# A change to a kernel

A Trainium2 kernel in raw Bass. Each change is traced through the code before it is run; then its result is given, and at the end why.

## The inputs

From the reference program:

~~~python
kernel_name = 'mk_adj_resnorm_d2_adj_512_050c91'
_drawn_inputs = setup_inputs
def setup_inputs(seed: int = 0):
    np.random.seed(seed)
    _w = jnp.asarray
    def _rec_inputs():
        import jax
        import jax.numpy as jnp
        _gk = jax.random.key(seed)
        x = -0.0002928 + 1 * jax.random.normal(jax.random.fold_in(_gk, 1), (3327, 512), jnp.float32)
        _a = jax.random.bernoulli(jax.random.fold_in(_gk, 2), 0.00961827, (3327, 3327))
        _af = _a.astype(jnp.float32)
        adj = _af
        return x, adj
    x, adj = _rec_inputs()
    def _L0_gnn_setup():
        import jax, jax.numpy as jnp
        import numpy as np
        N = 8192
        D = 512
        L = 2
        NEG_SLOPE = 0.01
        def _gat_layer(x, W, adj):
            proj = x @ W
            Wh, Ws = jnp.split(proj, 2, axis=-1)
            scores = Wh @ Ws.T
            a = jax.nn.softmax(scores, axis=-1) * adj
            out = a @ Wh
            out = out + x
            return jax.nn.leaky_relu(out, NEG_SLOPE)
        key = jax.random.key(seed)
        k1, k2, k3 = jax.random.split(key, 3)
        inputs = jax.random.normal(k1, (N, D), dtype=jnp.float32)
        adj = jax.random.randint(k2, (N, N), 0, 2).astype(jnp.float32)
        W_stack = jax.random.normal(k3, (L, D, 2 * D), dtype=jnp.float32) * (1.0 / np.sqrt(D))
        return {'inputs': inputs, 'adj': adj, 'W_stack': W_stack}
    _L0_gnn_all = _L0_gnn_setup()
    _L0_gnn_in = {k: v for k, v in _L0_gnn_all.items() if k in ('W_stack', )}
    del _L0_gnn_all
    def _L1_gnn_setup():
        import jax, jax.numpy as jnp
        import numpy as np
        def _bin_sign(v):
            return jnp.sign(v)
        def _bin_sign_z(v):
            return jnp.maximum(jnp.sign(v), 0.0)
        key = jax.random.key(seed)
        k1, k2, k3 = jax.random.split(key, 3)
        N, D_IN, D_OUT = (8192, 512, 512)
        x = jax.random.normal(k1, (N, D_IN), dtype=jnp.float32)
        support = jax.random.uniform(k2, (N, N), dtype=jnp.float32)
        weight = jax.random.normal(k3, (D_OUT, D_IN), dtype=jnp.float32)
        return {'x': x, 'support': support, 'weight': weight}
    _L1_gnn_all = _L1_gnn_setup()
    _L1_gnn_in = {k: v for k, v in _L1_gnn_all.items() if k in ('weight', )}
    del _L1_gnn_all
    return {
        "x": x,
        "adj": adj,
        "L0_gnn_W_stack": _L0_gnn_in["W_stack"],
        "L1_gnn_weight": _L1_gnn_in["weight"],
    }
def setup_inputs(seed=0):
    import zlib
    import numpy as np
    out = dict(_drawn_inputs(seed))
    spreads = {}
    factors = {}
    for name, (base, spread) in spreads.items():
        noise = np.random.default_rng([zlib.crc32(name.encode()), seed]).standard_normal(out[name].shape)
        drawn = base * np.exp(spread * noise) if base else spread * noise
        out[name] = jnp.asarray(drawn.astype(out[name].dtype))
    for name, factor in factors.items():
        out[name] = (out[name] * factor).astype(out[name].dtype)
    return out
~~~

## The kernel

This version passes the check below. Parts that the changes do not touch are left out, as marked.

~~~python
import math
from contextlib import ExitStack
import concourse.bass as bass
from concourse import mybir
from concourse.alu_op_type import AluOpType as ALU
ACT = mybir.ActivationFunctionType
F32 = mybir.dt.float32
F32R = mybir.dt.float32r
F16 = mybir.dt.float16
BF16 = mybir.dt.bfloat16
U16 = mybir.dt.uint16
U32 = mybir.dt.uint32
AX_X = mybir.AxisListType.X
REDUCE_MAX = bass.bass_isa.ReduceOp.max
P = 128
HI, LO = 0, 1
# ... lines 17 to 20 left out
TOP = 2.0 ** 14
VALUE_TOP = 2.0 ** 12
LOWEST = -3.0e38
LEAST_BOUND = 1e-15
LOW_BITS = 0xFFFF
EXPONENT_BITS = 0x7F800000
# ... lines 27 to 60 left out
    def link(self, instruction):
        self.done += 1
        instruction.then_inc(self.sem, 1)
        self.engine.wait_ge(self.sem, self.base + self.done)
def build(nc, N, x, adj, adj_t, w_stack, weight, out):
    NP, D = x.shape
    T = NP // P
    DC = D // P
    J = T // 2
    LAYERS = w_stack.shape[0]
    assert T == 4 * WIDE + 2 and D == BANK
    with ExitStack() as whole:
        def sem(name):
            return whole.enter_context(nc.semaphore(name))
        def keep(name, shape, dt):
            return whole.enter_context(nc.sbuf_tensor(name, shape, dt))
        kept = {
            "scales": keep("scales", [P, LAYERS, 8], F32),
# ... lines 79 to 91 stand in the diff
            "adj_checked", "pad_zeroed", "weight_loaded", "negative_made", "signs_made", "signs_turned",
            "above", "bits_turned", "sign_products", "products_kept")}
        sems.update({name: [sem(f"{name}{r}") for r in range(count)] for name, count in (
            ("w_loaded", 4), ("x_loaded", 4), ("x_turned", 4), ("keys_turned", 2), ("adj_loaded", 3), ("row_loaded", 2),
            ("first_loaded", 2), ("stored", 2), ("products_stored", 2),
            ("project_chain", LAYERS), ("attend_chain", LAYERS), ("adj_cast", LAYERS))})
        sems["q_ready"] = [[sem(f"q_ready{b}{n}") for n in range(3)] for b in (0, 1)]
        sems["probs_ready"] = [[sem(f"probs_ready{b}{u}") for u in (0, 1)] for b in range(LAG)]
        dram = {
            "out": out, "x_first": x, "adj": adj, "adj_t": adj_t, "w_stack": w_stack, "weight": weight,
# ... lines 102 to 108 left out
        with ExitStack() as s:
            values_at = ceil_div(nc.sbuf_base, 32) * 32
            held = {
                "values": s.enter_context(nc.sbuf_tensor("values", [P, T, 2, D], F16)),
                "keys_t": s.enter_context(nc.sbuf_tensor("keys_t", [P, 2, 7, 2, 2 * WIDE * P], F16)),
# ... lines 114 to 116 left out
            def small(name, shape, dt):
                return s.enter_context(nc.sbuf_tensor(name, shape, dt))
            def at(offset, name, shape, dt):
                return nc.alloc_sbuf_tensor_at(name, shape, dt, offset=ARENA + offset)
            projects = [project(nc, sems, layer, dram, kept, held, small, at, T, DC, D) for layer in range(LAYERS)]
            held["products_r"] = nc.alloc_sbuf_tensor_at("products_r", [P, T, D], F32R, offset=values_at)
            signs = {}
            binary = binary_layer(nc, sem, sems, LAYERS, dram, kept, held, small, at, signs, T, DC, D)
            attends = [attend(nc, sems, layer, LAYERS, dram, kept, held, small, at, projects[layer],
# ... lines 126 to 128 left out
            with nc.Block() as block:
# ... lines 130 to 152 left out
                @block.tensor
                def _(pe):
                    for layer in range(LAYERS):
# ... lines 156 to 162 stand in the diff
WIDE = 6
LAG = 3
RING, X_RING, FILL = 4, 3, 5
# ... lines 166 to 173 left out
    return sum(len(cast_steps(layer, pair, layers, pairs)) for pair in range(pairs))
# ... lines 175 to 178 left out
    AT_X16, AT_X_T, AT_KB, AT_KB + 8192, AT_KB + 14336, AT_VB, AT_KEY_ROWS, AT_KEY_ROWS + 4096)
AT_PEAKS = AT_KEY_ROWS + 6144
AT_LAST_KEYS, AT_LAST_SUMS = AT_W16 + 8192, AT_W16 + 12288
# ... lines 182 to 188 stand in the diff
    x_in = dram["x_first"] if layer == 0 else dram["x_mid"]
    (w_loaded, w_seen, w_peak, w_peak_all, w_scale_ready, w_hi, w_split, squared, norm_peak, norm_all,
     row_scale_ready, evict_ready) = (
        sems[n] for n in ("w_loaded", "w_seen", "w_peak", "w_peak_all", "w_scale_ready", "w_hi", "w_split", "squared",
                          "norm_peak", "norm_all", "row_scale_ready", "evict_ready"))
    x_loaded, x_turned = sems["x_loaded"], sems["x_turned"]
    x_hi, x_lo, rows_made, rows_copied, keys_summed, queries_begun, queries_summed = (
        sems[n] for n in ("x_hi", "x_lo", "rows_made", "rows_copied", "keys_summed", "queries_begun",
                          "queries_summed"))
    keys_hi, keys_lo, values_hi, values_lo, sums_hi, sums_lo = (
        sems[n] for n in ("keys_hi", "keys_lo", "values_hi", "values_lo", "sums_hi", "sums_lo"))
    keys_turned, sums_stored = sems["keys_turned"], sems["sums_stored"]
    mixed, accumulated, scores_read, stored, adj_checked, masked = (
        sems[n] for n in ("mixed", "accumulated", "scores_read", "stored", "adj_checked", "masked"))
    W2 = w_stack.shape[2]
    H = D // 2
    J = T // 2
    PIECES = W2 * DC // D
    FIRST = 4
    LOADS_AHEAD = 11
    first_pair, first_tile = layer * J, layer * T
# ... lines 210 to 212 left out
    w16 = at(AT_W16, f"w16_p{layer}", [P, 2, DC, W2], F16)
    x16 = at(AT_X16, f"x16_p{layer}", [P, X_RING, 2, D], F16)
    x_t = at(AT_X_T, f"x_t_p{layer}", [P, RING, 2 * DC, P], F16)
# ... lines 216 to 220 left out
    last_key_rows = at(AT_LAST_KEYS, f"last_key_rows_p{layer}", [P, 2, 4 * H], F16)
    last_sum_rows = at(AT_LAST_SUMS, f"last_sum_rows_p{layer}", [P, 2, 4 * H], F16)
    x_t_last = keys_last[:].rearrange("p h c n -> p (h c n)").rearrange("p (t k n) -> p t k n", t=2, k=2 * DC)
# ... lines 224 to 229 stand in the diff
    pairs_in = x_in.rearrange("(j two p) d -> j p two d", p=P, two=2)
    if layer == 0:
        w_raw = keys_t[:].rearrange("p h b c n -> p (h b c n)")[:, 0:2 * DC * W2].bitcast(F32)
        w_raw = w_raw.rearrange("p (c n) -> p c n", n=W2)
    else:
        peak_row, w_peak_out, w_peak_in = dram["peak_row"], sems["w_peak_out"], sems["w_peak_in"]
        w_peaks = at(AT_PEAKS, f"w_peaks_p{layer}", [P, P], F32)
        w_piece = at(AT_W_PIECE, f"w_piece_p{layer}", [P, D], F32)
    chain = Chain(None, sems["project_chain"][layer])
    def landed_turn(t):
        g = first_tile + t
        return 16 * (g // RING + 1)
    def turn_sem(t):
        return x_turned[(first_tile + t) % RING]
    def load_sem(i):
        return x_loaded[(first_pair + i) % RING]
    def landed_load(i):
        return 16 * ((first_pair + i) // RING + 1)
# ... lines 248 to 260 stand in the diff
    def see_piece(dve, k):
# ... lines 262 to 275 stand in the diff
        for half in (HI, LO):
            sp.wait_ge(keys_turned[half], 16 * layer * (J - 1))
        sp.dma_start(w_peaks[:], peak_row.partition_broadcast(P)).then_inc(w_peak_in, 16)
# ... lines 279 to 297 stand in the diff
        c, cols = piece_of(k)
        dve.wait_ge(w_hi, 2 * DC + k + 1)
        dve.scalar_tensor_tensor(out=w16[:, LO, c, cols], in0=w_piece[:], scalar=scales[:, W_SCALE:W_SCALE + 1],
                                 in1=w16[:, HI, c, cols], op0=ALU.mult, op1=ALU.subtract).then_inc(w_split, 1)
    def top_over_root(dve, out, squared_norms, spare):
        bits = spare.bitcast(U32)
        chain.link(dve.tensor_scalar(spare, squared_norms, LEAST_BOUND * LEAST_BOUND, None, ALU.max))
        chain.link(dve.tensor_scalar(bits, bits, 24, None, ALU.logical_shift_right))
        chain.link(dve.tensor_scalar(bits, bits, -1.0, TOP_OVER_ROOT, ALU.mult, ALU.add))
        return dve.tensor_scalar(out.bitcast(U32), bits, 23, None, ALU.logical_shift_left)
    def scale_rows(dve, tiles):
        top_over_root(dve, row_scale[:, tiles], norms2[:, tiles], roots[:, 0, tiles]).then_inc(row_scale_ready, 1)
    def scale_early_rows(dve):
        scale_rows(dve, slice(0, early))
    def scale_layer(dve):
# ... lines 313 to 318 stand in the diff
        chain.link(dve.tensor_scalar(facts[:, 7:8], facts[:, 7:8], VALUE_TOP / TOP / math.sqrt(D), None, ALU.mult))
        chain.link(dve.tensor_tensor(scales[:, SCALE:SCALE + 1].bitcast(U32), facts[:, 7:8].bitcast(U32),
                                     exponent[:, 0:1], ALU.bitwise_and))
        chain.link(dve.reciprocal(facts[:, 8:9], scales[:, W_SCALE:W_SCALE + 1]))
# ... lines 323 to 329 stand in the diff
        chain.link(dve.tensor_scalar(scales[:, NEG_INV2:NEG_INV2 + 1],
                                     scales[:, KEY_SCALE_INV2:KEY_SCALE_INV2 + 1], -1.0, None, ALU.mult))
        chain.link(dve.tensor_scalar(scales[:, OUT_SCALE:OUT_SCALE + 1], facts[:, 10:11],
                                     1.0 / PROB_SCALE, None, ALU.mult))
# ... lines 334 to 345 left out
    def turned(t):
        return x_t_last[:, t - T + 2] if t >= T - 2 else x_t[:, t % RING]
    def keys_made(i):
        return kb[:, 0, 0:4] if i == last_pair else kb[:, i % 2, B11:]
    def cols_of(side):
        return slice(D, 2 * D) if side == 0 else slice(0, D)
    def row_bank(t, side):
        i, two = t // 2, t % 2
        return p_rows[:, 3 + 4 * side if i == last_pair else 4 * (i % 2) + 2 * two + side]
    def load_x(sp, i):
        if first_pair + i >= RING:
# ... lines 357 to 360 left out
            for u in (0, 1):
                sp.wait_ge(stored[u], 16 * (first_pair - J + i + 1))
        sp.dma_start(x_rows[:, 2 * i:2 * i + 2], pairs_in[i]).then_inc(load_sem(i), 16)
# ... lines 364 to 370 stand in the diff
        t = max(t for t in range(T) if t % X_RING == r)
        engine.wait_ge(turn_sem(t), landed_turn(t))
    def turn_keys(sp, i):
        if i < J - 1:
            for half, done in ((HI, keys_hi), (LO, keys_lo)):
                sp.wait_ge(done, first_pair + i + 1)
                sp.dma_start_transpose(
                    keys_t[:, half, :, :, i * P:(i + 1) * P].rearrange("p b c n -> p (b c) n"),
                    key_rows[:, half]).then_inc(keys_turned[half], 16)
        else:
            sp.wait_ge(rows_made, 2 * (first_tile + T))
            for half, done in ((HI, keys_hi), (LO, keys_lo)):
                sp.wait_ge(done, first_pair + i + 1)
                for two in (0, 1):
                    sp.dma_start_transpose(
                        keys_last[:, half, :, two * P:(two + 1) * P],
                        last_key_rows[:, half, two * D:(two + 1) * D]).then_inc(keys_turned[half], 16)
# ... lines 388 to 392 left out
    def x_hi_half(act, t):
        if t >= X_RING:
            act.wait_ge(turn_sem(t - X_RING), landed_turn(t - X_RING))
# ... lines 396 to 398 left out
        act.wait_ge(row_scale_ready, row_scales(t))
        act.wait_ge(load_sem(t // 2), landed_load(t // 2))
        act.activation(x16[:, t % X_RING, HI], x_rows[:, t], ACT.Copy,
                       scale=row_scale[:, t:t + 1]).then_inc(x_hi, 1)
    def x_lo_half(dve, t):
        dve.wait_ge(row_scale_ready, row_scales(t))
        dve.wait_ge(x_hi, first_tile + t + 1)
        dve.scalar_tensor_tensor(out=x16[:, t % X_RING, LO], in0=x_rows[:, t],
                                 scalar=row_scale[:, t:t + 1], in1=x16[:, t % X_RING, HI],
                                 op0=ALU.mult, op1=ALU.subtract).then_inc(x_lo, 1)
    def values_hi_half(act, i):
        act.wait_ge(x_lo, first_tile + 2 * i + 2)
        act.wait_ge(rows_copied, 4 * (first_pair + i + 1))
        act.activation(values[:, 2 * i:2 * i + 2, HI], va[i % 2][:].rearrange("p (t b) n -> p t (b n)", t=2),
                       ACT.Copy).then_inc(values_hi, 1)
    def values_lo_half(dve, i):
        dve.wait_ge(values_hi, first_pair + i + 1)
        dve.tensor_tensor(values[:, 2 * i:2 * i + 2, LO], va[i % 2][:].rearrange("p (t b) n -> p t (b n)", t=2),
                          values[:, 2 * i:2 * i + 2, HI], ALU.subtract).then_inc(values_lo, 1)
    def keys_hi_half(act, i):
        act.wait_ge(rows_copied, 4 * (first_pair + i) + 3)
# ... lines 420 to 422 left out
        if 1 <= i < last_pair:
            act.wait_ge(keys_turned[HI], 16 * (layer * (J + 1) + i))
            act.wait_ge(keys_lo, first_pair + i)
        act.activation(rows_of_keys(i)[:, HI, 0:used * H], keys_made(i).rearrange("p b n -> p (b n)"),
                       ACT.Copy).then_inc(keys_hi, 1)
    def keys_lo_half(dve, i):
        used = 4 if i == J - 1 else 7
        dve.wait_ge(keys_hi, first_pair + i + 1)
        if 1 <= i < last_pair:
            dve.wait_ge(keys_turned[LO], 16 * (layer * (J + 1) + i))
        dve.tensor_tensor(rows_of_keys(i)[:, LO, 0:used * H], keys_made(i).rearrange("p b n -> p (b n)"),
                          rows_of_keys(i)[:, HI, 0:used * H], ALU.subtract).then_inc(keys_lo, 1)
    def sums_hi_half(act, i):
# ... lines 436 to 439 left out
        act.activation(rows_of_sums(i)[:, HI], query_sums(i),
                       ACT.Copy).then_inc(sums_hi, 1)
    def sums_lo_half(dve, i):
        dve.wait_ge(sums_hi, first_pair + i + 1)
        dve.tensor_tensor(rows_of_sums(i)[:, LO], query_sums(i),
                          rows_of_sums(i)[:, HI], ALU.subtract).then_inc(sums_lo, 1)
    def begin_query_sums(dve, i):
        a = va[i % 2]
        dve.wait_ge(rows_copied, 4 * (first_pair + i + 1))
# ... lines 449 to 454 left out
    def end_query_sums(pool, i):
# ... lines 456 to 459 left out
            pool.wait_ge(sums_lo, first_pair + i)
        pool.tensor_tensor(query_sum(i, S2), query_sum(i, S1), a[:, A11], ALU.subtract).then_inc(queries_summed, 1)
        pool.wait_ge(queries_summed, done + 1)
# ... lines 463 to 469 stand in the diff
                act.wait_ge(keys_lo, first_pair + i - 1)
            into = kb[:, i % 2, B11:B22] if two == 0 else kb[:, i % 2, B12:B22 + 1:3]
            if i == last_pair:
                into = kb[:, 0, 2 * two:2 * two + 2]
        else:
            if i >= 2:
                act.wait_ge(queries_begun, 2 * (first_pair + i - 1))
                act.wait_ge(queries_summed, 2 * (first_pair + i - 1))
                act.wait_ge(values_lo, first_pair + i - 1)
            elif i == 0 and layer > 0:
# ... lines 480 to 486 stand in the diff
            pe.wait_ge(turn_sem(t), landed_turn(t))
            pe.wait_ge(rows_copied, 4 * (first_pair + last_pair - 1 + side) if t == T - 2
                       else 4 * (first_pair + last_pair) + 1 + side)
        for n, (xh, wh) in enumerate(((HI, HI), (HI, LO), (LO, HI))):
            last = pe.matmul(row_bank(t, side), turned(t)[:, xh * DC + c, :], w16[:, wh, c, cols_of(side)],
                             start=(c == 0 and n == 0), stop=(c == DC - 1 and n == 2))
        if c == DC - 1:
            last.then_inc(rows_made, 1)
# ... lines 495 to 502 stand in the diff
            turn_x(sp, 1)
            for i in range(3, LOADS_AHEAD):
# ... lines 505 to 509 left out
        for i in range(J):
            if 2 * i >= RING:
# ... lines 512 to 529 left out
    def pool_program(pool):
        def sum_keys(i):
            b = kb[:, i % 2]
            pool.wait_ge(rows_copied, 4 * (first_pair + i) + 3)
# ... lines 534 to 537 left out
            pool.tensor_tensor(b[:, T3], b[:, B22], b[:, B12], ALU.subtract).then_inc(keys_summed, 1)
            pool.wait_ge(keys_summed, done + 1)
            pool.tensor_tensor(b[:, T2], b[:, B22], b[:, T1], ALU.subtract).then_inc(keys_summed, 1)
# ... lines 541 to 547 stand in the diff
            sum_keys(i)
            end_query_sums(pool, i)
# ... lines 550 to 558 stand in the diff
            if n >= 8:
                act.wait_ge(squared, n - 7)
            act.activation(squares[:, n % 8], x_rows[:, t], ACT.Square,
                           accum_out=norms2[:, t:t + 1]).then_inc(squared, 1)
        if layer == 0:
            square_rows(0)
            square_rows(1)
            x_hi_half(act, 0)
# ... lines 567 to 576 stand in the diff
            x_hi_half(act, 3)
            for t in range(FIRST + 2, T, 2):
                square_rows(t)
            x_hi_half(act, 4)
        act.wait_ge(evict_ready, layer + 1)
# ... lines 582 to 590 left out
    def dve_program(dve):
        chain.engine = dve
        def square_rows(t):
            dve.wait_ge(load_sem(t // 2), landed_load(t // 2))
            chain.link(dve.tensor_tensor_reduce(dumped, x_rows[:, t], x_rows[:, t], 1.0, 0.0,
                                                ALU.mult, ALU.add, norms2[:, t:t + 1]))
        def lo_w(c, side):
# ... lines 598 to 625 stand in the diff
            for t in range(FIRST + 3, T, 2):
                square_rows(t)
            dve.wait_ge(squared, FIRST + (T - FIRST) // 2)
# ... lines 629 to 638 left out
    def pe_program(pe):
        def make_rows(t, side):
            i, two = t // 2, t % 2
            if i >= 2:
                pe.wait_ge(rows_copied, 4 * (first_pair + i - 2) + 2 * two + side + 1)
            elif layer > 0 and (two, side) == (1, 1):
                pe.wait_ge(accumulated, earlier_units - 1 + i)
# ... lines 646 to 652 stand in the diff
                for n, (xh, wh) in enumerate(((HI, HI), (HI, LO), (LO, HI))):
                    last = pe.matmul(out, x_t[:, t % RING, xh * DC + c, :], w16[:, wh, c, cols],
                                     start=(c == 0 and n == 0), stop=(c == DC - 1 and n == 2))
# ... lines 656 to 662 stand in the diff
    return {"pool": pool_program, "act": act_program, "dve": dve_program, "pe": pe_program, "sp": sp_program,
            "sp_tail": sp_tail, "turn_last_keys": turn_last_keys, "store_last_sums": store_last_sums,
            "sum_last_queries": sum_last_queries, "last_rows": last_rows, "copy_rows": copy_rows,
# ... lines 666 to 668 left out
            "load_piece": load_piece, "see_piece": see_piece, "peak_of_pieces": peak_of_pieces,
            "send_w_peak": send_w_peak, "fetch_w_peaks": fetch_w_peaks, "join_w_peaks": join_w_peaks, "scale_w": scale_w, "piece_hi": piece_hi, "piece_lo": piece_lo,
            "scale_early_rows": scale_early_rows, "load_x": load_x, "turn_x": turn_x, "x_hi_half": x_hi_half,
            "x_lo_half": x_lo_half, "pieces": PIECES, "chain": chain}
SET_A, SET_B, SET_E = 0, 1, 2
def attend(nc, sems, layer, layers, dram, kept, held, small, at, now, ahead, binary, signs, N, T, DC, D):
    norms2, var_eps, adj_low = (kept[n] for n in ("norms2", "var_eps", "adj_low"))
    scales = kept["scales"][:, layer]
# ... lines 677 to 682 left out
    (products_made, scores_copied, scores_read, shift_ready, drop_ready, drop_done, exp_done, masked, probs_hi,
     probs_split, mixed, accumulated, x_used, rows_done, adj_checked, pad_zeroed) = (
        sems[n] for n in ("products_made", "scores_copied", "scores_read", "shift_ready", "drop_ready", "drop_done",
                          "exp_done", "masked", "probs_hi", "probs_split", "mixed", "accumulated", "x_used",
                          "rows_done", "adj_checked", "pad_zeroed"))
    q_ready, adj_loaded, probs_ready = sems["q_ready"], sems["adj_loaded"], sems["probs_ready"]
    row_loaded, first_loaded, stored = (sems[n] for n in ("row_loaded", "first_loaded", "stored"))
    rows_made, rows_copied, queries_summed, keys_lo, values_lo, sums_lo, keys_turned, sums_stored = (
        sems[n] for n in ("rows_made", "rows_copied", "queries_summed", "keys_lo", "values_lo", "sums_lo",
                          "keys_turned", "sums_stored"))
    own, adj_cast = sems["attend_chain"][layer], sems["adj_cast"]
    products_stored = sems["products_stored"]
    if last_layer:
        weight_loaded, negative_made, signs_made, signs_turned = (
            sems[n] for n in ("weight_loaded", "negative_made", "signs_made", "signs_turned"))
        above, bits_turned, sign_products, products_kept = (
            sems[n] for n in ("above", "bits_turned", "sign_products", "products_kept"))
# ... lines 700 to 705 left out
    passes = ((HI, HI), (HI, LO), (LO, HI))
    pieces = ahead["pieces"] if ahead else 0
    piece_windows = {}
    for n in range(2 * pieces):
        piece_windows[STEPS * (1 + n // 2 + n // pieces) + (1, 4)[n % 2]] = n
# ... lines 711 to 771 left out
    peaks = small(f"peaks_a{layer}", [P, 2, 2, 3], F32)
    shift = small(f"shift_a{layer}", [P, 2, 2], F32)
    drop = small(f"drop_a{layer}", [P, 2, 2], F32)
    factor = small(f"factor_a{layer}", [P, LAG + 1, 2], F32)
    sums = small(f"sums_a{layer}", [P, LAG + 1, 2], F32)
    total = small(f"total_a{layer}", [P, 2], F32)
    r = small(f"r_a{layer}", [P, 4], F32)
    stats = small(f"stats_a{layer}", [P, 8], F32)
    waited = small(f"waited_a{layer}", [P, 1], F32)
    def slot(w):
        return (first_window + w) % 2
    def bank(w, name):
# ... lines 784 to 794 left out
    def turn_queries(sp, i, n):
# ... lines 796 to 805 left out
        rows, into = (
# ... lines 807 to 809 left out
        sp.dma_start_transpose(into, rows).then_inc(q_ready[b][n], 16)
    def turn_first_queries(sp, n):
        turn_queries(sp, 0, n)
    def sp_program(sp):
        def load_adj(w, u):
# ... lines 815 to 823 left out
            sp.dma_start(adj_rows[:, n % ADJ_RING, 0:width(w)],
                         adj[t * P:(t + 1) * P, at_col:at_col + width(w)]).then_inc(adj_loaded[n % ADJ_RING], 16)
# ... lines 826 to 835 left out
        def load_x(i):
# ... lines 837 to 839 left out
            for u in (0, 1):
# ... lines 841 to 845 left out
                sp.dma_start(x_rows[:, u], x_in[t * P:(t + 1) * P, :]).then_inc(row_loaded[u], 16)
# ... lines 847 to 865 left out
        for w in range(windows + STEPS + 2):
# ... lines 867 to 874 left out
            if ahead and piece_windows.get(w - 3, -1) == pieces - 1:
                ahead["send_w_peak"](sp)
            if ahead and piece_windows.get(w - 5, -1) == pieces - 1:
# ... lines 878 to 882 left out
            if w == 3:
                now["turn_last_keys"](sp)
                if last_layer:
                    sp.wait_ge(rows_made, 2 * T * layers)
# ... lines 887 to 923 left out
            else:
                for t, u in late_tiles(w, 4, 5):
                    store(t)
                if 0 <= w - windows < RING:
# ... lines 928 to 948 left out
    def pe_program(pe):
        def strassen(w, name, q_block, k_block, first):
            cols = slice(step_of(w) * 2 * P, (step_of(w) + 1) * 2 * P)
            for c in range(2):
                for n, (qh, kh) in enumerate(passes):
                    last = pe.matmul(bank(w, name), queries(pair_of(w), q_block, qh, c),
                                     keys_t[:, kh, k_block, c, cols],
# ... lines 956 to 958 left out
        def plain(w, name, u):
            for c in range(DC):
                for n, (qh, kh) in enumerate(passes):
                    last = pe.matmul(bank(w, name), queries(pair_of(w), (A11, A12, A21, A22)[2 * u + c // 2], qh, c % 2),
# ... lines 963 to 965 left out
        def mix(w, u, piece):
# ... lines 967 to 972 left out
            if piece == 0:
                if w >= 1:
                    pe.wait_ge(accumulated, through(w - 1, u))
                else:
                    pe.wait_ge(rows_copied, 4 * (first_pair + J) - 1 + u)
# ... lines 978 to 990 left out
        def keys_there(w):
            if pair_of(w) == 0:
                for half in (HI, LO):
                    pe.wait_ge(keys_turned[half], 16 * (layer * (J + 1) + (2 * step_of(w) + 2 if wide(w) else J + 1)))
        def rows_gone(w):
            if w < 2:
                pe.wait_ge(rows_copied, 4 * (first_pair + J - 2 + w))
# ... lines 998 to 1049 left out
    def act_program(act):
        def copy_scores(w, n):
# ... lines 1052 to 1057 left out
            act.activation(quarter(w, u, odd), as_quarter(bank(w, SET_A)), ACT.Copy).then_inc(scores_copied, 1)
        def exps(w):
# ... lines 1060 to 1062 left out
            for u in (0, 1):
                piece = row[:, slot(w), u, 0:valid(w)]
                act.activation(piece, piece, ACT.Exp, bias=shift[:, slot(w), u:u + 1],
                               scale=scales[:, KEY_SCALE_INV2:KEY_SCALE_INV2 + 1],
# ... lines 1067 to 1070 left out
        def halve(w, u):
# ... lines 1072 to 1078 left out
            act.activation(halves[:, n % HALF_RING, 0:width(w)], row[:, slot(w), u, 0:width(w)],
                           ACT.Copy, scale=PROB_SCALE).then_inc(probs_hi, 1)
        def keep_product(t):
            act.wait_ge(sign_products, t + 1)
            if t < binary["made_here"]:
                act.wait_ge(stored[t % 2], 16 * (first_pair + t // 2 + 1))
                act.activation(product_rows[:, t % 2], out_bank(1), ACT.Copy).then_inc(products_kept, 1)
            else:
                act.wait_ge(products_made, products_before(windows - STEPS + 2))
                act.activation(binary["home"](t), sign_bank(t).rearrange("p (two n) -> p two n", two=2),
                               ACT.Copy).then_inc(products_kept, 1)
        for w in range(windows + STEPS + 2):
# ... lines 1091 to 1117 left out
            if ahead and w == STEPS:
                for half in (HI, LO):
                    act.wait_ge(keys_turned[half], 16 * (layer + 1) * (J + 1))
                act.wait_ge(sums_stored, 16 * (first_pair + J))
            if ahead and pieces <= piece_windows.get(w - 1, -1):
                ahead["piece_hi"](act, piece_windows[w - 1] - pieces)
            if ahead and 0 <= w - windows < FILL:
                ahead["x_hi_half"](act, w - windows)
    def pool_program(pool):
        casts = sum(casts_of(before, layers, J) for before in range(layer))
        for w in range(windows):
# ... lines 1129 to 1132 left out
            for u in (0, 1):
                n = unit(w, u)
                pool.wait_ge(adj_loaded[n % ADJ_RING], 16 * (n // ADJ_RING + 1))
                pool.wait_ge(exp_done, n + 1)
                piece = row[:, slot(w), u, 0:width(w)]
                pool.tensor_tensor(piece, piece, adj_rows[:, n % ADJ_RING, 0:width(w)],
                                   ALU.mult).then_inc(masked, 1)
# ... lines 1140 to 1147 left out
    def dve_program(dve):
        chain = Chain(dve, own)
        if ahead:
            ahead["chain"].engine = dve
        def read_sum(w, u, odd, name):
            dve.tensor_tensor_reduce(quarter(w, u, odd), quarter(w, u, odd), as_quarter(bank(w, name)),
# ... lines 1154 to 1163 left out
        def read_rest(w):
            if wide(w):
                dve.wait_ge(products_made, products_before(w) + 6)
                dve.tensor_scalar(quarter(w, 1, 0), as_quarter(bank(w, SET_A)), 1.0, LOWEST, ALU.mult, ALU.max,
# ... lines 1168 to 1170 left out
            else:
                for u, name in ((0, SET_A), (1, SET_B)):
                    dve.wait_ge(products_made, products_before(w) + u + 1)
                    dve.tensor_scalar(row[:, slot(w), u, 0:valid(w)], bank(w, name)[:, 0:valid(w)],
                                      1.0, LOWEST, ALU.mult, ALU.max,
# ... lines 1176 to 1178 left out
        def make_shift(w):
# ... lines 1180 to 1182 left out
            chain.link(dve.reduce_max(peaks[:, 1 - b, :, 2], peaks[:, b, :, among], AX_X))
            dve.tensor_scalar(shift[:, b], peaks[:, 1 - b, :, 2], scales[:, NEG_INV2:NEG_INV2 + 1], None,
                              ALU.mult).then_inc(shift_ready, 1)
# ... lines 1186 to 1188 left out
        def split(w, u):
# ... lines 1190 to 1192 left out
            dve.scalar_tensor_tensor(out=half[:, width(w):2 * width(w)], in0=row[:, slot(w), u, 0:width(w)],
                                     scalar=PROB_SCALE, in1=half[:, 0:width(w)],
                                     op0=ALU.mult, op1=ALU.subtract).then_inc(probs_split, 1)
# ... lines 1196 to 1203 left out
        def accumulate(w, u):
            dve.wait_ge(mixed, through(w, u))
            if w == 0:
                for half in (HI, LO):
                    dve.wait_ge(keys_turned[half], 16 * (layer * (J + 1) + J - 1))
            if step_of(w) == 0:
                dve.tensor_copy(acc[:, u], out_bank(u)).then_inc(accumulated, 1)
            else:
                dve.wait_ge(accumulated, through(w - 1, u))
                dve.scalar_tensor_tensor(out=acc[:, u], in0=acc[:, u], scalar=factor[:, sum_slot(w), u:u + 1],
                                         in1=out_bank(u), op0=ALU.mult, op1=ALU.add).then_inc(accumulated, 1)
        def add_rows(i):
# ... lines 1216 to 1218 left out
            for u in (0, 1):
                dve.wait_ge(row_loaded[u], 16 * (first_pair + i + 1))
# ... lines 1221 to 1223 left out
                dve.scalar_tensor_tensor(out=work[:, u], in0=acc[:, u], scalar=r[:, 2 + u:3 + u],
                                         in1=x_rows[:, u], op0=ALU.mult, op1=ALU.add).then_inc(x_used, 1)
        def make_y(i, u):
# ... lines 1227 to 1230 left out
            if not last_layer:
                dve.scalar_tensor_tensor(out=y, in0=y, scalar=SLOPE, in1=y,
                                         op0=ALU.mult, op1=ALU.max).then_inc(rows_done, 1)
# ... lines 1234 to 1251 left out
        def check_adj(w, u):
            n = unit(w, u)
            dve.wait_ge(adj_loaded[n % ADJ_RING], 16 * (n // ADJ_RING + 1))
            words = adj_rows[:, n % ADJ_RING, 0:width(w)].bitcast(U16).rearrange("p (c two) -> p two c", two=2)
            dve.reduce_max(adj_low[:, n:n + 1], words[:, 0], AX_X).then_inc(adj_checked, 1)
        def make_signs(q):
            cols = slice(q * D, (q + 1) * D)
            dve.wait_ge(weight_loaded, 16)
            for half in (HI, LO):
                dve.wait_ge(keys_turned[half], 16 * layers * (J + 1))
            dve.tensor_scalar(negative[:, cols], weight_rows[:, cols], 0.0, None, ALU.is_lt).then_inc(negative_made, 1)
# ... lines 1263 to 1327 left out
def binary_layer(nc, sem, sems, layers, dram, kept, held, small, at, signs, T, DC, D):
# ... lines 1329 to 1331 left out
    above, products_made, products_kept, scores_read, accumulated, stored, products_stored, adj_cast, keys_turned = (
        sems[n] for n in ("above", "products_made", "products_kept", "scores_read", "accumulated", "stored",
# ... lines 1334 to 1337 left out
    (roots, rstd_made, low_bits_found, low_bits_gathered, low_bits_max,
     low_bits_ready, adj_hi_made, adj_lo_made, sums_done, var_made, std_made,
     rows_done, own, products_wide, adj_loaded, half_summed, end_chain, end_half_done) = (sem(f"{n}_b") for n in names)
# ... lines 1341 to 1359 left out
    waited = small("waited_b", [P, 1], F32)
# ... lines 1361 to 1398 left out
    def find_low_bits(dve):
        dve.reduce_max(flag[:, 0:1], adj_low[:], AX_X).then_inc(low_bits_found, 1)
# ... lines 1401 to 1405 left out
    def note_low_bits(dve):
        dve.wait_ge(low_bits_gathered, 16)
        dve.reduce_max(flag[0:1, 1:2], low_row[0:1], AX_X).then_inc(low_bits_max, 1)
# ... lines 1409 to 1415 left out
    def sp_program(sp):
        def split_tiles():
            sp.wait_ge(rows_done, T)
            for t, b in row_tiles(sp, T):
                if from_tile(t, 1):
                    sp.wait_ge(adj_lo_made, t)
                sp.dma_start(adj_raw[:], adj_t[bass.ds(t * P, P), :]).then_inc(adj_loaded, 16)
# ... lines 1423 to 1480 left out
    def act_program(act):
# ... lines 1482 to 1487 left out
        def copy_hi(t):
            act.wait_ge(adj_loaded, 16 * (t + 1))
            if from_tile(t, 1):
                act.wait_ge(sums_done, T + t)
            act.activation(adj_hi[:], adj_raw[:], ACT.Copy).then_inc(adj_hi_made, 1)
# ... lines 1493 to 1514 left out
        act.activation(root[:], var_eps[:], ACT.Sqrt).then_inc(roots, 1)
# ... lines 1516 to 1520 left out
    def dve_program(dve):
# ... lines 1522 to 1524 left out
        chain = Chain(dve, own, LINKS)
        def finish_tile(t, b, bank, done):
# ... lines 1527 to 1541 left out
            dve.tensor_scalar(y_rows[:, b], work[:, b], stats[:, b, 6:7], std[:, b, 2:3],
                              ALU.subtract, ALU.mult).then_inc(rows_done, 1)
            assert chain.done == LINKS
        def finish_end(t, b):
# ... lines 1546 to 1560 left out
            for side, done in ((0, end_half_done), (1, rows_done)):
                dve.tensor_scalar(y_rows[:, b, parts[side]], work[:, b, parts[side]], stats[:, b, 6:7], std[:, b, 2:3],
                                  ALU.subtract, ALU.mult).then_inc(done, 1)
# ... lines 1564 to 1575 left out
        dve.wait_ge(roots, 1)
        dve.reciprocal(rstd[:], root[:]).then_inc(rstd_made, 1)
# ... lines 1578 to 1612 left out
~~~

## The check

Each version is built for the chip and then run in the instruction-level simulator with its race detector on. The run must end, and the outputs must be finite and agree with the reference within bounds. A version can fail by a data race, a semaphore race, a deadlock, NaN or inf, wrong values, a read of memory that it has not written, or a refusal by the build. The simulator fills memory that was never written with NaN and refuses most reads of bytes that still belong to an earlier tile.

## Change 1, to the kernel above

~~~diff
--- before.py
+++ after.py
@@ -79,13 +79,14 @@
             "norms2": keep("norms2", [P, T], F32),
             "row_scale": keep("row_scale", [P, T], F32),
             "evict": keep("evict", [P, T], F32),
+            "evict_values": keep("evict_values", [P, T], F32),
             "var_eps": keep("var_eps", [P, T], F32),
             "adj_low": keep("adj_low", [P, 2 * J * STEPS], F32),
         }
         sems = {name: sem(name) for name in (
             "w_seen", "w_peak", "w_peak_out", "w_peak_in", "w_peak_all", "w_scale_ready", "w_hi", "w_split", "squared",
             "norm_peak",
-            "norm_all", "row_scale_ready", "evict_ready", "x_hi", "x_lo", "rows_made", "rows_copied",
+            "norm_all", "row_scale_ready", "evict_ready", "values_evict_ready", "x_hi", "x_lo", "rows_made", "rows_copied",
             "keys_summed", "queries_begun", "queries_summed", "keys_hi", "keys_lo", "values_hi", "values_lo",
             "sums_hi", "sums_lo", "sums_stored", "products_made", "scores_copied", "scores_read", "shift_ready", "drop_ready", "drop_done",
             "exp_done", "masked", "probs_hi", "probs_split", "mixed", "accumulated", "x_used", "rows_done",
@@ -156,7 +157,7 @@
                         projects[layer]["pe"](pe)
                         attends[layer]["pe"](pe)
                     binary["pe"](pe)
-SCALE, KEY_SCALE_INV2, NEG_INV2, OUT_SCALE, W_SCALE = 0, 1, 2, 3, 4
+SCALE, KEY_SCALE_INV2, NEG_INV2, OUT_SCALE, W_SCALE, W_SCALE_VALUES = 0, 1, 2, 3, 4, 5
 B12, B11, B21, B22, T1, T2, T3, T4 = range(8)
 A11, A12, A21, A22, S1, S2, S3, S4 = range(8)
 STEPS = 7
@@ -182,7 +183,8 @@
 AT_WEIGHT, AT_NEGATIVE, AT_SIGNS = AT_W16, AT_W16 + 8192, AT_W16 + 12288
 AT_SIGNS_T, AT_BITS, AT_BITS_T, AT_WORK = AT_W16, AT_W16 + 4096, AT_W16 + 5120, AT_W16 + 8192
 def project(nc, sems, layer, dram, kept, held, small, at, T, DC, D):
-    norms2, row_scale, evict = (kept[n] for n in ("norms2", "row_scale", "evict"))
+    norms2, row_scale = (kept[n] for n in ("norms2", "row_scale"))
+    evict = (kept["evict"], kept["evict_values"] if layer == 0 else kept["evict"])
     scales = kept["scales"][:, layer]
     values, keys_t, keys_last, p_rows = (held[n] for n in ("values", "keys_t", "keys_last", "banks"))
     w_stack, s_rows = dram["w_stack"], dram["s_rows"]
@@ -224,6 +226,8 @@
     squares = kb[:].rearrange("p e (s b) n -> p (e s) (b n)", b=2)
     dumped = va[1][:, 0:2].rearrange("p b n -> p (b n)")
     facts = small(f"facts_p{layer}", [P, 24], F32)
+    side_facts = small(f"side_facts_p{layer}", [P, 2, 8], F32) if layer == 0 else None
+    values_evict_ready = sems["values_evict_ready"]
     roots = small(f"roots_p{layer}", [P, 2, T], F32)
     exponent = small(f"exponent_p{layer}", [P, T], U32)
     x_rows = values[:].bitcast(F32).rearrange("p t h d -> p t (h d)")
@@ -248,13 +252,13 @@
     def piece_sem(n):
         return w_loaded[n % DC]
     def landed_piece(n):
-        return 16 * (n // DC + 2)
+        return 16 * (n // DC + 3)
     def piece_of(k):
         return k // 2, slice(k % 2 * D, (k % 2 + 1) * D)
     def load_piece(sp, n):
         c, cols = piece_of(n % PIECES)
         if 1 <= n <= PIECES:
-            sp.wait_ge(w_seen, DC + n)
+            sp.wait_ge(w_seen, 2 * DC + n)
         elif n > PIECES:
             sp.wait_ge(w_split, 2 * DC + n - PIECES)
         sp.dma_start(w_piece[:], w_stack[layer, c * P:(c + 1) * P, cols]).then_inc(piece_sem(n), 16)
@@ -262,14 +266,17 @@
         dve.wait_ge(piece_sem(k), landed_piece(k))
         dve.reduce_max(facts[:, 12 + k:13 + k], w_piece[:], AX_X, apply_absolute_value=True).then_inc(w_seen, 1)
     def peak_of_pieces(dve):
-        pieces = DC if layer == 0 else PIECES
-        dve.wait_ge(w_seen, pieces if layer == 0 else DC + pieces)
-        dve.reduce_max(facts[:, 0:1], facts[:, 12:12 + pieces], AX_X).then_inc(w_peak, 1)
-    def spread_w_peak(pool):
-        pool.wait_ge(w_peak, layer + 1)
-        pool.partition_all_reduce(facts[:, 1:2], facts[:, 0:1], P, REDUCE_MAX).then_inc(w_peak_all, 1)
+        dve.wait_ge(w_seen, 2 * DC + PIECES)
+        dve.reduce_max(facts[:, 0:1], facts[:, 12:12 + PIECES], AX_X).then_inc(w_peak, 1)
+    def peak_of_side(dve, side):
+        dve.wait_ge(w_seen, DC * (side + 1))
+        dve.reduce_max(side_facts[:, side, 0:1], facts[:, 12 + DC * side:12 + DC * (side + 1)], AX_X).then_inc(w_peak, 1)
+    def spread_w_peak(pool, side):
+        pool.wait_ge(w_peak, side + 1)
+        pool.partition_all_reduce(side_facts[:, side, 1:2], side_facts[:, side, 0:1], P,
+                                  REDUCE_MAX).then_inc(w_peak_all, 1)
     def send_w_peak(sp):
-        sp.wait_ge(w_peak, layer + 1)
+        sp.wait_ge(w_peak, 3)
         sp.dma_start(peak_row[:], facts[:, 0:1]).then_inc(w_peak_out, 16)
     def fetch_w_peaks(sp):
         sp.wait_ge(w_peak_out, 16)
@@ -279,19 +286,32 @@
     def join_w_peaks(dve):
         dve.wait_ge(w_peak_in, 16)
         dve.reduce_max(facts[:, 1:2], w_peaks[:], AX_X).then_inc(w_peak_all, 1)
+    def w_scale(side):
+        return scales[:, W_SCALE:W_SCALE + 1] if side == 0 else scales[:, W_SCALE_VALUES:W_SCALE_VALUES + 1]
+    def scale_side(dve, side):
+        if side == 0:
+            chain.link(dve.memset(exponent[:], EXPONENT_BITS))
+        own = side_facts[:, side]
+        dve.wait_ge(w_peak_all, side + 1)
+        chain.link(dve.tensor_scalar(own[:, 2:3], own[:, 1:2], LEAST_BOUND, None, ALU.max))
+        chain.link(dve.reciprocal(own[:, 3:4], own[:, 2:3]))
+        chain.link(dve.tensor_scalar(own[:, 4:5], own[:, 3:4], TOP, None, ALU.mult))
+        dve.tensor_tensor(w_scale(side).bitcast(U32), own[:, 4:5].bitcast(U32),
+                          exponent[:, 0:1], ALU.bitwise_and).then_inc(w_scale_ready, 1)
+        dve.wait_ge(w_scale_ready, side + 1)
     def scale_w(dve):
         chain.link(dve.memset(exponent[:], EXPONENT_BITS))
-        dve.wait_ge(w_peak_all, layer + 1)
+        dve.wait_ge(w_peak_all, 3)
         chain.link(dve.tensor_scalar(facts[:, 2:3], facts[:, 1:2], LEAST_BOUND, None, ALU.max))
         chain.link(dve.reciprocal(facts[:, 3:4], facts[:, 2:3]))
         chain.link(dve.tensor_scalar(facts[:, 4:5], facts[:, 3:4], TOP, None, ALU.mult))
         dve.tensor_tensor(scales[:, W_SCALE:W_SCALE + 1].bitcast(U32), facts[:, 4:5].bitcast(U32),
                           exponent[:, 0:1], ALU.bitwise_and).then_inc(w_scale_ready, 1)
-        dve.wait_ge(w_scale_ready, layer + 1)
+        dve.wait_ge(w_scale_ready, 3)
     def piece_hi(act, k):
         c, cols = piece_of(k)
         act.wait_ge(piece_sem(PIECES + k), landed_piece(PIECES + k))
-        act.wait_ge(w_scale_ready, layer + 1)
+        act.wait_ge(w_scale_ready, 3)
         act.activation(w16[:, HI, c, cols], w_piece[:], ACT.Copy,
                        scale=scales[:, W_SCALE:W_SCALE + 1]).then_inc(w_hi, 1)
     def piece_lo(dve, k):
@@ -313,6 +333,9 @@
         dve.reduce_max(facts[:, 5:6], norms2[:], AX_X).then_inc(norm_peak, 1)
         if layer == 0:
             x_lo_half(dve, 4)
+        if layer == 0:
+            chain.link(dve.tensor_tensor(facts[:, 3:4], side_facts[:, 0, 3:4], side_facts[:, 1, 3:4], ALU.min))
+            chain.link(dve.reciprocal(facts[:, 21:22], w_scale(1)))
         dve.wait_ge(norm_all, layer + 1)
         chain.link(top_over_root(dve, facts[:, 11:12], facts[:, 6:7], facts[:, 20:21]))
         chain.link(dve.tensor_tensor(facts[:, 7:8], facts[:, 11:12], facts[:, 3:4], ALU.mult))
@@ -323,7 +346,10 @@
         chain.link(dve.tensor_tensor(facts[:, 9:10], facts[:, 8:9], scales[:, SCALE:SCALE + 1], ALU.mult))
         dve.wait_ge(row_scale_ready, row_scales(T - 1))
         chain.link(dve.reciprocal(roots[:, 1], row_scale[:]))
-        dve.tensor_scalar(evict[:], roots[:, 1], facts[:, 9:10], None, ALU.mult).then_inc(evict_ready, 1)
+        dve.tensor_scalar(evict[0][:], roots[:, 1], facts[:, 9:10], None, ALU.mult).then_inc(evict_ready, 1)
+        if layer == 0:
+            chain.link(dve.tensor_tensor(facts[:, 22:23], facts[:, 21:22], scales[:, SCALE:SCALE + 1], ALU.mult))
+            dve.tensor_scalar(evict[1][:], roots[:, 1], facts[:, 22:23], None, ALU.mult).then_inc(values_evict_ready, 1)
         chain.link(dve.reciprocal(facts[:, 10:11], scales[:, SCALE:SCALE + 1]))
         chain.link(dve.tensor_tensor(scales[:, KEY_SCALE_INV2:KEY_SCALE_INV2 + 1],
                                      facts[:, 10:11], facts[:, 10:11], ALU.mult))
@@ -364,7 +390,7 @@
     def turn_x(sp, t):
         sp.wait_ge(x_lo, first_tile + t + 1)
         if t >= RING:
-            sp.wait_ge(rows_made, 2 * (first_tile + t - RING + 1))
+            sp.wait_ge(rows_made, 4 if layer == 0 and t == RING else 2 * (first_tile + t - RING + 1))
         sp.dma_start_transpose(turned(t),
                                x16[:, t % X_RING].rearrange("p h d -> p (h d)")).then_inc(turn_sem(t), 16)
     def x_turned_of_slot(engine, r):
@@ -463,7 +489,7 @@
         pool.tensor_tensor(query_sum(i, S4), a[:, A12], query_sum(i, S2), ALU.subtract).then_inc(queries_summed, 1)
     def copy_rows(act, t, side):
         i, two = t // 2, t % 2
-        act.wait_ge(rows_made, 2 * (first_tile + t) + side + 1)
+        act.wait_ge(rows_made, 4 if layer == 0 and i == 0 else 2 * (first_tile + t) + side + 1)
         bank = row_bank(t, side).rearrange("p (b n) -> p b n", n=H)
         if side == 0:
             if i >= 2:
@@ -480,7 +506,9 @@
                 for u in (0, 1):
                     act.wait_ge(stored[u], 16 * first_pair)
             into = va[i % 2][:, 2 * two:2 * two + 2]
-        act.activation(into, bank, ACT.Copy, scale=evict[:, t:t + 1]).then_inc(rows_copied, 1)
+        if layer == 0 and (t, side) == (0, 1):
+            act.wait_ge(values_evict_ready, 1)
+        act.activation(into, bank, ACT.Copy, scale=evict[side][:, t:t + 1]).then_inc(rows_copied, 1)
     def last_rows(pe, k):
         t, side, c = T - 2 + k // 8, k // 4 % 2, k % 4
         if c == 0:
@@ -495,8 +523,10 @@
     def sp_program(sp, turn_first_queries):
         if layer == 0:
             load_x(sp, 0)
-            for c in range(DC):
-                sp.dma_start(w_raw[:, c], w_stack[layer, c * P:(c + 1) * P, :]).then_inc(w_loaded[c], 16)
+            for side in (0, 1):
+                for c in range(DC):
+                    sp.dma_start(w_raw[:, c, cols_of(side)],
+                                 w_stack[layer, c * P:(c + 1) * P, cols_of(side)]).then_inc(w_loaded[c], 16)
             load_x(sp, 1)
             turn_x(sp, 0)
             load_x(sp, 2)
@@ -541,7 +571,8 @@
             pool.wait_ge(keys_summed, done + 3)
             pool.tensor_tensor(b[:, T4], b[:, B21], b[:, T2], ALU.subtract).then_inc(keys_summed, 1)
         if layer == 0:
-            spread_w_peak(pool)
+            spread_w_peak(pool, 0)
+            spread_w_peak(pool, 1)
         pool.wait_ge(norm_peak, layer + 1)
         pool.partition_all_reduce(facts[:, 6:7], facts[:, 5:6], P, REDUCE_MAX).then_inc(norm_all, 1)
         for i in range(last_pair):
@@ -550,9 +581,9 @@
     def sum_last_queries(pool):
         end_query_sums(pool, last_pair)
     def act_program(act):
-        def halve_w(c, cols):
-            act.activation(w16[:, HI, c, cols], w_raw[:, c, cols], ACT.Copy,
-                           scale=scales[:, W_SCALE:W_SCALE + 1]).then_inc(w_hi, 1)
+        def halve_w(c, side):
+            cols = cols_of(side)
+            act.activation(w16[:, HI, c, cols], w_raw[:, c, cols], ACT.Copy, scale=w_scale(side)).then_inc(w_hi, 1)
         def square_rows(t):
             n = t if t < FIRST else FIRST + (t - FIRST) // 2
             act.wait_ge(load_sem(t // 2), landed_load(t // 2))
@@ -567,10 +598,10 @@
             x_hi_half(act, 1)
             square_rows(2)
             square_rows(3)
-            act.wait_ge(w_scale_ready, layer + 1)
             for side in (0, 1):
+                act.wait_ge(w_scale_ready, side + 1)
                 for c in range(DC):
-                    halve_w(c, cols_of(side))
+                    halve_w(c, side)
                 if side == 0:
                     x_hi_half(act, 2)
             square_rows(FIRST)
@@ -598,28 +629,31 @@
             cols = cols_of(side)
             dve.wait_ge(w_hi, DC * side + c + 1)
             dve.scalar_tensor_tensor(out=w16[:, LO, c, cols], in0=w_raw[:, c, cols],
-                                     scalar=scales[:, W_SCALE:W_SCALE + 1], in1=w16[:, HI, c, cols],
+                                     scalar=w_scale(side), in1=w16[:, HI, c, cols],
                                      op0=ALU.mult, op1=ALU.subtract).then_inc(w_split, 1)
-        def see_w(c):
-            dve.wait_ge(w_loaded[c], 16)
-            dve.reduce_max(facts[:, 12 + c:13 + c], w_raw[:, c], AX_X,
+        def see_w(c, side):
+            dve.wait_ge(w_loaded[c], 16 * (side + 1))
+            dve.reduce_max(facts[:, 12 + DC * side + c:13 + DC * side + c], w_raw[:, c, cols_of(side)], AX_X,
                            apply_absolute_value=True).then_inc(w_seen, 1)
         if layer == 0:
             dve.wait_ge(squared, 2)
             scale_rows(dve, slice(0, 2))
-            see_w(0)
+            see_w(0, 0)
             x_lo_half(dve, 0)
-            see_w(1)
-            see_w(2)
-            see_w(3)
-            peak_of_pieces(dve)
+            for c in range(1, DC):
+                see_w(c, 0)
+            peak_of_side(dve, 0)
             x_lo_half(dve, 1)
-            scale_w(dve)
+            scale_side(dve, 0)
+            for c in range(DC):
+                see_w(c, 1)
+                lo_w(c, 0)
+            peak_of_side(dve, 1)
             dve.wait_ge(squared, FIRST)
             scale_rows(dve, slice(2, FIRST))
-            for side in (0, 1):
-                for c in range(DC):
-                    lo_w(c, side)
+            scale_side(dve, 1)
+            for c in range(DC):
+                lo_w(c, 1)
             x_lo_half(dve, 2)
             square_rows(FIRST + 1)
             x_lo_half(dve, 3)
@@ -646,7 +680,7 @@
             out = row_bank(t, side)
             cols = cols_of(side)
             for c in range(DC):
-                if t == 0 and layer == 0:
+                if t < 2 and layer == 0:
                     pe.wait_ge(w_split, DC * side + c + 1)
                 elif t == 0 and side == 0:
                     pe.wait_ge(w_split, 2 * DC + PIECES)
@@ -656,7 +690,12 @@
             last.then_inc(rows_made, 1)
         if layer > 0:
             pe.wait_ge(scores_read, first_pair * (4 * WIDE + 2))
-        for t in range(T - 2):
+        if layer == 0:
+            for side in (0, 1):
+                for t in (0, 1):
+                    pe.wait_ge(turn_sem(t), landed_turn(t))
+                    make_rows(t, side)
+        for t in range(0 if layer else 2, T - 2):
             pe.wait_ge(turn_sem(t), landed_turn(t))
             make_rows(t, 0)
             make_rows(t, 1)
~~~

### Trace

1. Hunks in order:
- New SBUF `evict_values` [P, T] and semaphore `values_evict_ready`.
- New scale column `W_SCALE_VALUES` = 5 of 8.
- `evict` becomes a pair, distinct only in layer 0.
- New `side_facts` [P, 2, 8] in layer 0.
- `landed_piece` and `load_piece` bases rise. `peak_of_pieces` serves layer 1 only. `peak_of_side`, `spread_w_peak(pool, side)` and `scale_side` are new, and the layer 1 thresholds become 3.
- `scale_layer` gains a `min`, a reciprocal and a second evict tensor.
- `turn_x`, `copy_rows`: `rows_made` thresholds of 4 for the first pair in layer 0.
- SP loads W in halves, two DMAs per `w_loaded[c]`.
- Pool spreads twice. ACT and DVE handle the halves by side.
- PE makes tiles 0 and 1 side by side.

2. Counts on `w_seen`, DC = 4. Layer 0 makes `see_w(0..3, 0)` then `see_w(0..3, 1)`: 8 increments, all on DVE. `peak_of_side` waits for 4, then 8. In layer 1, W2 = 2D, so PIECES = 8. `load_piece(1)` waits for 2*4 + 1 = 9, which is the see of piece 0; `load_piece(8)` waits for 16; `peak_of_pieces` waits for 16. These agree.

3. Counts on `w_peak`, `w_peak_all`, `w_scale_ready`. Layer 0 gives 2 each, layer 1 one more. The waits are for 1, 2 and 3. They match.

4. Columns. `see_w(3, 1)` writes 12 + 4 + 3 = 19, so `facts[:, 19:20]`. Column 20 is the spare of `top_over_root`; 21 and 22 are new and inside 24. `side_facts` uses columns 0 to 4 of 8. No overlap.

5. Could the engines deadlock at the start? DVE does `scale_side(0)`, after Pool has seen `w_peak` 1. It then does `see_w(0, 1)` and `lo_w(0, 0)`, which needs `w_hi` 1. ACT has already done squares 0 to 3 and x halves 0 and 1; x half 1 needs only the first row scale. It then waits for `w_scale_ready` 1 and issues four halves. After those, `x_hi_half(act, 2)` needs the second row scale, and DVE reaches `scale_rows(dve, slice(2, FIRST))` after `lo_w(3, 0)` and `peak_of_side(1)`, neither of which needs x half 2. ACT's side 1 halves wait for 2, given by `scale_side(1)`. No cycle shows.

6. PE order: (t0, s0), (t1, s0), (t0, s1), (t1, s1). `rows_made` reaches 4 only after all. `copy_rows` for i = 0 waits for 4. For t = 2, side 0, it waits for 5, which matches the later order. `turn_x(4)` overwrites slot 0 of `x_t` and waits for 4, so both readers of tile 0 are done; `turn_x(5)` waits for 2*(5-4+1) = 4. The banks are 4*0 + 2*two + side = 0, 2, 1, 3: separate. The `t < 2` weight waits cover side 0 by `w_split` 1..4 and side 1 by 5..8. Closed.

7. Scales. Keys are evicted by 1/W_SCALE and values by 1/W_SCALE_VALUES, each times SCALE and 1/row_scale. `facts[:, 3:4]` takes the smaller reciprocal, hence the larger peak, as the old bound did. `facts[:, 21:22]` is linked before `facts[:, 22:23]` reads it. `evict[1]` is awaited before `copy_rows(0, 1)`, and later ACT copies follow that wait on the same queue. Values hold.

8. `w_loaded[c]`. The old code issued one DMA per semaphore in layer 0. The new code is `for side in (0, 1): for c in range(DC): sp.dma_start(...).then_inc(w_loaded[c], 16)`. For c = 0: the side 0 DMA brings 16, and four issues later the side 1 DMA brings another 16. SP has no wait among these eight instructions. So both DMAs of `w_loaded[0]` can be in flight together.

9. The reader is `dve.wait_ge(w_loaded[c], 16 * (side + 1))`, for side 0 a wait for 16. Could only the first DMA's increments meet it? The Trainium skill's DMA page says each DMA is spread over up to 16 engines that finish independently, and that two DMAs in flight sharing one semaphore can fill each other's count. It also says completion is not FIFO per issuing engine. For c = 0, for example, 12 increments of side 0 plus 4 of side 1 make 16 while four engines' share of side 0 is still missing. `see_w(0, 0)` would then read unwritten parts of `w_raw[:, 0, D:2D]`.

10. Does any other wait separate the two? `load_x(sp, 0)` precedes both, while `load_x(sp, 1)` and `turn_x(sp, 0)` follow both. DVE's `see_w(0, 0)` releases nothing SP needs before the side 1 issue. Nothing closes it. The wait for 32 in `see_w(c, 1)` is sound, since only two DMAs contribute by then.

11. Layer 1 pieces on the same semaphores: `landed_piece(0)` = 48, after 32 from layer 0. Pieces n and n + 4 are separated by `w_seen`, or by `w_split` in the second round, so that reuse is ordered, unlike step 8.

12. Weighing: counts, order, columns and scaling hold. The fault is the wait for 16 on `w_loaded[c]`, which increments of two concurrent DMAs can meet, on the first instructions of the run and regardless of schedule. The underlying read may also be seen as a data race, but the ambiguous wait is met first. A semaphore race is the forecast.

Verdict before the run: it fails with a semaphore race (chance of passing: 12 in 100).

### Result

The version failed with a semaphore race.

~~~text
SemaphoreRace: DVE (I-9752) waits for semaphore $152 w_loaded0 >= 16, which can be met by SP (I-109) (incremented it to 16) and also by SP (I-113) (incremented it to 32): on hardware the wait may pass after either.
~~~

## Trying a fix

Steps 8 to 10 found it: DVE I-9752 is `see_w(0, 0)`'s wait for 16 on $152 `w_loaded0`; SP's I-109 and I-113 are the two unseparated half loads. SP must see 16 on `w_loaded[c]` before issuing half 1; this covers all four semaphores and leaves the later counts alone.

~~~diff
--- before.py
+++ after.py
@@ -526,4 +526,6 @@
             for side in (0, 1):
                 for c in range(DC):
+                    if side == 1:
+                        sp.wait_ge(w_loaded[c], 16)
                     sp.dma_start(w_raw[:, c, cols_of(side)],
                                  w_stack[layer, c * P:(c + 1) * P, cols_of(side)]).then_inc(w_loaded[c], 16)
~~~

Each second increment is now ordered after the full first one, so only the side 0 load can meet the wait for 16. Totals stay at 32, so `see_w(c, 1)` and `landed_piece` still match. The new SP waits need only DMAs already issued, so they add no cycle. A fault hidden in the reordered rows or the second evict scale remains possible, but their counts agree on recount. Chance of passing: 85 in 100.

The patched version passed the check.

The run confirms that SP's wait for 16 before each side 1 load removes the ambiguity; the patched version was not run on a chip. The patch cures the fault with more order than needed, since the two halves write disjoint columns: it gives up the overlap of the two loads of one `c`, and `load_x(sp, 1)` is issued behind the waits. A second set of four semaphores for side 1, with the counts of `see_w` and `landed_piece` set to match, should also mend it.

## Why change 1 failed

The rule that decides is from the Trainium skill's DMA page: completion is not FIFO per issuing engine, so two in-flight DMAs on one semaphore can fill each other's count. Before the change one full-width DMA used each semaphore in layer 0, so its wait had a single source.

A chip would likely be harmed too (not run). By that page the wait can pass with part of `w_raw[:, 0, D:2D]` not landed, so the keys' peak could be wrong, and `halve_w(0, 0)` could read missing weights.

The trace in hindsight. The forecast was right, and by the real cause; steps 8 to 10 decided it. Recounting `w_seen` (8, 9, 16), `w_peak` (1, 2, 3), the banks 0, 2, 1, 3 and `landed_piece(0)` = 48 confirms steps 2, 3, 6 and 11. Step 5 rests partly on the left-out `row_scales`. Step 12's remark on a data race stays untested by the failing run. The patched version passed with the side-by-side tile order, the two scales and the `rows_made` thresholds unchanged, which bears out steps 5 to 7 for the simulator.

To carry over. When one DMA is split into several that keep incrementing the same semaphore, check whether any intermediate wait can be met by increments of a later DMA that is ordered neither after that wait nor after the increments which the wait counts; issue order on SP does not order completion.
